# Reuse of expert 0's split weights for its second pass: weight loads, hi/lo splits and their semaphore counts across SP, ACT, DVE and PE

A Trainium2 kernel in raw Bass, reviewed for correctness before it was run.

## The reference

~~~python
import numpy as np
import jax
import jax.numpy as jnp
def _softmax(x, axis=-1):
    return jax.nn.softmax(x, axis=axis)
def _gelu(x):
    return jax.nn.gelu(x, approximate=True)
def _silu(x):
    return jax.nn.silu(x)
def _sigmoid(x):
    return jax.nn.sigmoid(x)
def _layernorm(x, axis=-1, eps=1e-05):
    m = jnp.mean(x, axis=axis, keepdims=True)
    v = jnp.var(x, axis=axis, keepdims=True)
    return (x - m) / jnp.sqrt(v + eps)
def _scatter_add(tgt, idx, src, axis=0):
    return tgt.at[idx].add(src)
def _segment_sum(src, seg, n):
    return jax.ops.segment_sum(src, seg, n)
kernel_name = 'mk_flamingo_gated_d1_seqx_r2_0bf9e9'
def setup_inputs(seed: int=0):
    np.random.seed(seed)
    _w = jnp.asarray
    def _rec_inputs():
        import jax
        import jax.numpy as jnp
        _rk = jax.random.key(seed)
        x = 7.22e-05 + 1 * jax.random.normal(jax.random.fold_in(_rk, 1), (16, 256, 1024), jnp.float32)
        _lenS = 256 - jax.random.randint(jax.random.fold_in(_rk, 7), (16,), 0, max(1, 256 // 4) + 1, jnp.int32)
        _lenS2 = 256 - jax.random.randint(jax.random.fold_in(_rk, 8), (16,), 0, max(1, 256 // 4) + 1, jnp.int32)
        _ctx_512P = jax.random.normal(jax.random.fold_in(_rk, 11), (16, 16, 256), jnp.float32)
        _ctx_512c = jax.random.dirichlet(jax.random.fold_in(_rk, 511), 0.3 * jnp.ones((16,), jnp.float32), (16, 256))
        _ctx_512t = jnp.einsum('bsk,bkd->bsd', _ctx_512c, _ctx_512P)
        _ctx_512t = _ctx_512t * jax.lax.rsqrt(jnp.mean(jnp.square(_ctx_512t)) + 1e-12) * 0.953939
        ctx_512 = -0.000514642 + 1.00011 * (_ctx_512t + 0.3 * jax.random.normal(jax.random.fold_in(_rk, 611), (16, 256, 256), jnp.float32))
        _g = jax.random.normal(jax.random.fold_in(_rk, 9001), (2, 1), jnp.float32)
        _g = jnp.sign(_g) * jnp.maximum(jnp.abs(_g), 1.0) + (_g == 0) * 1.0
        g_xattn = _g[0]
        g_ffn = _g[1]
        return (x, ctx_512, g_xattn, g_ffn)
    x, ctx_512, g_xattn, g_ffn = _rec_inputs()
    def _L0_xattn_setup():
        import jax, jax.numpy as jnp
        import numpy as np
        B, S, E = (2, 1024, 1024)
        QH, KVH = (32, 8)
        D = E // QH
        G = QH // KVH
        DROPOUT = 1.0
        key = jax.random.key(seed)
        k1, k2, k3 = jax.random.split(key, 3)
        q = jax.random.normal(k1, (B, S, E), dtype=jnp.float32)
        k = jax.random.normal(k2, (B, S, E // G), dtype=jnp.float32)
        v = jax.random.normal(k3, (B, S, E // G), dtype=jnp.float32)
        return {'q': q, 'k': k, 'v': v}
    _L0_xattn_all = _L0_xattn_setup()
    _L0_xattn_in = {k: v for k, v in _L0_xattn_all.items() if k in ()}
    del _L0_xattn_all
    def _L0_ffn_setup():
        import jax, jax.numpy as jnp
        import numpy as np
        B, S, H = (2, 512, 1024)
        I = 512
        E = 32
        Z = 32
        K = 8
        SCALE = 1.5
        CAP = 512
        EPS = 1e-20
        def _moe_forward(x, w_cls, bias, w_gate_up, w_down):
            T = x.shape[0] * x.shape[1]
            xf = x.reshape(T, H)
            logits = xf.astype(jnp.float32) @ w_cls.T
            scores = jax.nn.softmax(logits, axis=-1)
            _, topk_idx = jax.lax.top_k(scores + bias[None, :], K)
            w = jnp.take_along_axis(scores, topk_idx, axis=-1)
            w = w / (w.sum(-1, keepdims=True) + EPS) * SCALE
            routed = topk_idx < E
            w_r = jnp.where(routed, w, 0.0)
            w_z = jnp.where(routed, 0.0, w)
            N = T * K
            flat_ids = jnp.where(routed, topk_idx, E).reshape(-1)
            x_exp = jnp.repeat(xf, K, axis=0)
            order = jnp.argsort(flat_ids)
            ids_s = flat_ids[order]
            counts = jax.ops.segment_sum(jnp.ones(N, jnp.int32), flat_ids, num_segments=E + 1)
            starts = jnp.cumsum(counts) - counts
            pos = jnp.arange(N) - starts[ids_s]
            buf = jnp.zeros((E, CAP, H), xf.dtype).at[ids_s, pos].set(x_exp[order], mode='drop')
            gu = jnp.einsum('ech,ehf->ecf', buf, w_gate_up)
            g, u = jnp.split(gu, 2, axis=-1)
            act = jax.nn.silu(g) * u
            y = jnp.einsum('eci,eih->ech', act, w_down)
            valid = (ids_s < E) & (pos < CAP)
            y_tok = jnp.where(valid[:, None], y[jnp.clip(ids_s, 0, E - 1), jnp.clip(pos, 0, CAP - 1)], 0.0)
            y_exp = jnp.zeros((N, H), xf.dtype).at[order].set(y_tok).reshape(T, K, H)
            routed_out = jnp.einsum('tk,tkh->th', w_r, y_exp)
            out = routed_out * (1.0 + w_z.sum(-1, keepdims=True))
            return out.reshape(x.shape)
        key = jax.random.key(seed)
        ks = jax.random.split(key, 5)
        x = jax.random.normal(ks[0], (B, S, H), jnp.float32)
        w_cls = jax.random.normal(ks[1], (E + Z, H), jnp.float32) / np.float32(np.sqrt(H))
        bias = jax.random.normal(ks[2], (E + Z,), jnp.float32) * 0.02
        w_gate_up = jax.random.normal(ks[3], (E, H, 2 * I), jnp.float32) * 0.02
        w_down = jax.random.normal(ks[4], (E, I, H), jnp.float32) * 0.02
        return {'x': x, 'w_cls': w_cls, 'bias': bias, 'w_gate_up': w_gate_up, 'w_down': w_down}
    _L0_ffn_all = _L0_ffn_setup()
    _L0_ffn_in = {k: v for k, v in _L0_ffn_all.items() if k in ('w_cls', 'bias', 'w_gate_up', 'w_down')}
    del _L0_ffn_all
    return {'x': x, 'ctx_512': ctx_512, 'g_xattn': g_xattn, 'g_ffn': g_ffn, 'L0_ffn_w_cls': _L0_ffn_in['w_cls'], 'L0_ffn_bias': _L0_ffn_in['bias'], 'L0_ffn_w_gate_up': _L0_ffn_in['w_gate_up'], 'L0_ffn_w_down': _L0_ffn_in['w_down']}
def reference(x, ctx_512, g_xattn, g_ffn, L0_ffn_w_cls, L0_ffn_bias, L0_ffn_w_gate_up, L0_ffn_w_down):
    import jax
    import jax.numpy as jnp
    def _L0_xattn_ref(q, k, v):
        import jax, jax.numpy as jnp
        import numpy as np
        B, S, E = (2, 1024, 1024)
        QH, KVH = (32, 8)
        D = E // QH
        G = QH // KVH
        DROPOUT = 1.0
        b, s, _ = q.shape
        qh = q.reshape(b, s, KVH, G, D).transpose(0, 2, 3, 1, 4)
        kh = k.reshape(b, s, KVH, D).transpose(0, 2, 1, 3)
        vh = v.reshape(b, s, KVH, D).transpose(0, 2, 1, 3)
        scale = 1.0 / jnp.sqrt(jnp.float32(D))
        scores = jnp.einsum('bkgsd,bktd->bkgst', qh, kh) * scale
        attn = jax.nn.softmax(scores, axis=-1) / DROPOUT
        out = jnp.einsum('bkgst,bktd->bkgsd', attn, vh)
        return out.transpose(0, 3, 1, 2, 4).reshape(b, s, E)
    def _L0_ffn_ref(x, w_cls, bias, w_gate_up, w_down):
        import jax, jax.numpy as jnp
        import numpy as np
        B, S, H = (2, 512, 1024)
        I = 512
        E = 32
        Z = 32
        K = 8
        SCALE = 1.5
        CAP = 512
        EPS = 1e-20
        def _moe_forward(x, w_cls, bias, w_gate_up, w_down):
            T = x.shape[0] * x.shape[1]
            xf = x.reshape(T, H)
            logits = xf.astype(jnp.float32) @ w_cls.T
            scores = jax.nn.softmax(logits, axis=-1)
            _, topk_idx = jax.lax.top_k(scores + bias[None, :], K)
            w = jnp.take_along_axis(scores, topk_idx, axis=-1)
            w = w / (w.sum(-1, keepdims=True) + EPS) * SCALE
            routed = topk_idx < E
            w_r = jnp.where(routed, w, 0.0)
            w_z = jnp.where(routed, 0.0, w)
            N = T * K
            flat_ids = jnp.where(routed, topk_idx, E).reshape(-1)
            x_exp = jnp.repeat(xf, K, axis=0)
            order = jnp.argsort(flat_ids)
            ids_s = flat_ids[order]
            counts = jax.ops.segment_sum(jnp.ones(N, jnp.int32), flat_ids, num_segments=E + 1)
            starts = jnp.cumsum(counts) - counts
            pos = jnp.arange(N) - starts[ids_s]
            buf = jnp.zeros((E, CAP, H), xf.dtype).at[ids_s, pos].set(x_exp[order], mode='drop')
            gu = jnp.einsum('ech,ehf->ecf', buf, w_gate_up)
            g, u = jnp.split(gu, 2, axis=-1)
            act = jax.nn.silu(g) * u
            y = jnp.einsum('eci,eih->ech', act, w_down)
            valid = (ids_s < E) & (pos < CAP)
            y_tok = jnp.where(valid[:, None], y[jnp.clip(ids_s, 0, E - 1), jnp.clip(pos, 0, CAP - 1)], 0.0)
            y_exp = jnp.zeros((N, H), xf.dtype).at[order].set(y_tok).reshape(T, K, H)
            routed_out = jnp.einsum('tk,tkh->th', w_r, y_exp)
            out = routed_out * (1.0 + w_z.sum(-1, keepdims=True))
            return out.reshape(x.shape)
        return _moe_forward(x, w_cls, bias, w_gate_up, w_down)
    x = x + jnp.tanh(g_xattn[0]) * _L0_xattn_ref(_layernorm(x, axis=-1), ctx_512, ctx_512)
    x = x + jnp.tanh(g_ffn[0]) * _L0_ffn_ref(_layernorm(x, axis=-1), L0_ffn_w_cls, L0_ffn_bias, L0_ffn_w_gate_up, L0_ffn_w_down)
    return x
_drawn_inputs = setup_inputs
def setup_inputs(seed=0):
    import zlib
    import numpy as np
    out = dict(_drawn_inputs(seed))
    spreads = {}
    factors = {}
    for name, (base, spread) in spreads.items():
        noise = np.random.default_rng([zlib.crc32(name.encode()), seed]).standard_normal(out[name].shape)
        drawn = base * np.exp(spread * noise) if base else spread * noise
        out[name] = jnp.asarray(drawn.astype(out[name].dtype))
    for name, factor in factors.items():
        out[name] = (out[name] * factor).astype(out[name].dtype)
    return out
~~~

## The kernel before

This version passed the check below.

Parts that the change does not touch are left out, as marked.

~~~python
from contextlib import ExitStack
import concourse.bass as bass
from concourse import mybir
F32 = mybir.dt.float32
F16 = mybir.dt.float16
I32 = mybir.dt.int32
U32 = mybir.dt.uint32
ALU = mybir.AluOpType
ACT = mybir.ActivationFunctionType
AXX = mybir.AxisListType.X
P = 128
D = 32
G = 4
KV = 8
NH = G * KV
S = 256
T2 = S // P
H = NH * D
KB = H // P
NROUTED = 32
NALL = 64
TOPK = 8
CAP = 512
CT = CAP // P
UP_COLUMNS = {1: P, 2: 7 * P // 4, 3: 3 * P, 4: CAP}
FF = 512
FB = FF // P
ROUTE_SCALE = 1.5
LN_EPS = 1e-5
ROUTE_EPS = 1e-20
XS_SCALE = 64.0
C_SCALE = 16.0
W_SCALE = 256.0
A_SCALE = 32.0
M_SCALE = 32768.0
VW = 2 * D
NO_SLOT = float(1 << 20)
FILLS = ["M1", "Q0", "L", "Q1", "M0", "Q2", "C", "Q3"]
Q_SLOT = {3: 0, 4: 1, 6: 2}
CHUNKS = FB + 2
HALF = 1024
BLOCK_ORDER = (1, 2, 3, 0)
Y_BANK = (4, 0, 2, 4)
FREE = 2
Y_FREE = 8
LATE_BATCHES = 4
# ... lines 47 to 57 left out
def gated_block_kernel(nc, x, ctx_512, g_xattn, g_ffn, w_cls, bias, w_gate_up, w_down, out, nb=16, ne=NROUTED):
# ... lines 59 to 67 left out
    pairs = nc.dram_tensor("pairs", [ntok, 2 * H], F16).ap()
    lists = nc.dram_tensor("lists", [(NROUTED + 1) * CAP, 2], I32).ap()
# ... lines 70 to 72 left out
    with ExitStack() as whole:
        stack = [whole]
        def sb(name, shape, dt=F32):
            return stack[-1].enter_context(nc.sbuf_tensor(name, shape, dt))
        def sem(name):
            return whole.enter_context(nc.semaphore(name))
        psum = whole.enter_context(nc.psum_tensor("psum", [P, 8, 512], F32))
# ... lines 80 to 83 left out
        nothing = sb("nothing", [P, 1])
        xgt = sb("xgt", [P, 2, KB, CAP], F16)
        gslots = sb("gslots", [P, 2, CT, 2], I32)
        slots = sb("slots", [P, 2, CT, 2], I32)
# ... lines 88 to 105 left out
        xs = sb("xs", [P, T2, 2, H], F16)
        xt = sb("xt", [P, T2, 2, KB, P], F16)
        mx = sb("mx", [P, T2, NH])
        mpair = sb("mpair", [P, 2, T2, 2, NH // 2], F16)
        mneg = sb("mneg", [P, T2, NH // 2])
        mrow = sb("mrow", [32, 2, S], F16)
        wc = sb("wc", [P, KB, 2, NALL], F16)
        stats = sb("stats", [P, 2, T2, 2, 6])
        mv = sb("mv", [P, 2, T2, 2])
# ... lines 115 to 169 left out
        wraw = sb("wraw", [P, CHUNKS, 2048])
        wgu = sb("wgu", [P, FB, 2, 2, HALF], F16)
        sg = sb("sg", [P, 2, CAP])
        a32 = sb("a32", [P, 2, CAP])
# ... lines 174 to 182 left out
        X_BANK = (5, 7)
# ... lines 184 to 197 left out
        lists_out = [sem("lists_out0"), sem("lists_out1")]
        w_in = [sem(f"w_in{i}") for i in range(CHUNKS)]
        slots_in = [sem("slots_in0"), sem("slots_in1")]
        gslots_in = [sem("gslots_in0"), sem("gslots_in1")]
# ... lines 202 to 237 left out
        first_out = sem("first_out")
        wgu_hi, wgu_lo = sem("wgu_hi"), sem("wgu_lo")
        wdn_hi, wdn_lo = sem("wdn_hi"), sem("wdn_lo")
        gt_full, gt_free = sem("gt_full"), sem("gt_free")
        gu_full = sem("gu_full")
# ... lines 243 to 294 left out
        def on_pool(b):
            return not (isinstance(b, int) and b >= nb - 3)
        def apart(b):
            return isinstance(b, int) and b >= nb - 2
        def is_first(b):
            return isinstance(b, int) and b == 0
        def loops2(eng, step):
            step(0, 0, False)
            step(1, 1, False)
            trips = (nq - 4) // 2
            with eng.Fori(0, trips) as i:
                step(2 * i + 2, 0, False)
                step(2 * i + 3, 1, False)
            for e in range(2 * trips + 2, nq):
                step(e, e % 2, e == nq - 1)
        def weights_of(e):
            return 0 if is_first(e) else e - 1
        def first_wait(eng):
            for c in range(CT):
                eng.wait_ge(first_in[c], 16)
        block = whole.enter_context(nc.Block())
        @block.sync
        def _(sp):
            sp.dma_start(x1[:], x_v[0]).then_inc(x1_in, 16)
            sp.dma_start(wcraw, w_cls).then_inc(small_in, 16)
            sp.dma_start(gates[:, 0:1], g_xattn.rearrange("(a b) -> a b", a=1).to_broadcast([P, 1])).then_inc(small_in, 16)
            sp.dma_start(gates[:, 1:2], g_ffn.rearrange("(a b) -> a b", a=1).to_broadcast([P, 1])).then_inc(small_in, 16)
            sp.dma_start(bias_b[:], bias.rearrange("(a b) -> a b", a=1).to_broadcast([P, NALL])).then_inc(small_in, 16)
            sp.wait_ge(consts, 1)
            sp.dma_start(lists_all, empty[:].rearrange("p a w -> p (a w)")).then_inc(lists_set, 16)
            def load_x(b):
                sp.wait_ge(xq_ready, 2 * b)
                sp.dma_start(x1[:], x_v[b]).then_inc(x1_in, 16)
            def load_c(b):
                if not is_first(b):
# ... lines 330 to 385 left out
            def step(b, par):
# ... lines 387 to 391 left out
                if at_step(b, nb):
                    sp.wait_ge(t_full, 32 * nb)
                    for i in range(FB, CHUNKS):
                        weights(0, i)
                if on(b, 1):
                    turn_k(b + 1, 1 - par, 1)
# ... lines 398 to 417 left out
                if at_step(b, nb - 1):
# ... lines 419 to 422 left out
                    for i in range(FB):
                        weights(0, i)
                if on(b, 3) and not at_step(b, -1):
                    load_x(b + 3)
                if on(b, 2):
                    if at_step(b, -2):
                        turn_k(b + 2, par, 0)
                        q_high_rows(b + 2, par, 0)
                        q_low_rows(b + 2, par, 0)
                    elif not at_step(b, -1):
                        turn_k(b + 2, par, 0)
                        q_rows(b + 2, par, 0)
                if on(b, 1) and not at_step(b, -1):
                    maxima_rows(b + 1, 1 - par, 0)
                if on(b, 3):
                    load_c(b + 3)
                if on(b, -1):
                    turn_x(b - 1, 0)
                    turn_x(b - 1, 1)
                    store_pairs(b - 1)
            def weights(e, i):
                if not is_first(e):
                    if i < FB:
                        sp.wait_ge(wgu_lo, 2 * FB * (e - 1) + 2 * (i + 1))
                    else:
                        sp.wait_ge(wdn_lo, 2 * (e - 1) + i - FB + 1)
                if i < FB:
                    for h in range(2):
                        sp.dma_start(wraw[:, i, h * HALF:(h + 1) * HALF].rearrange("p (k f) -> p k f", k=KB),
                                     gu_v[weights_of(e)][:, :, h, i * P:(i + 1) * P]).then_inc(w_in[i], 16)
                else:
                    for h in range(2):
                        sp.dma_start(wraw[:, i, h * 1024:(h + 1) * 1024].rearrange("p (k f) -> p k f", k=FB // 2),
                                     dn_v[weights_of(e)][:, 2 * h:2 * h + 2, (i - FB) * 512:(i - FB + 1) * 512]).then_inc(w_in[i], 16)
            def get_gslots(e, par):
                if isinstance(e, int) and e == 2:
                    first_wait(sp)
                elif not (isinstance(e, int) and e < 2):
                    sp.wait_ge(gathered, 16 * CT * (e - 2))
                sp.dma_start(gslots[:, par], lists_v[e]).then_inc(gslots_in[par], 16)
            load_c(0)
            for b in range(-2, nb + 3):
                step(b, b % 2)
            def step2(e, par, last):
                if is_first(e):
                    for i in range(CHUNKS):
                        weights(1, i)
                    for half_out in lists_out:
                        sp.wait_ge(half_out, 8 * T2 * TOPK * (nb - 2))
                    sp.wait_ge(first_out, 2 * 16 * T2)
                    get_gslots(1, 1)
                    sp.dma_start(slots[:, 1], lists_v[1]).then_inc(slots_in[1], 16)
                    for half_out in lists_out:
                        sp.wait_ge(half_out, 8 * T2 * TOPK * nb)
                    get_gslots(2, 0)
                    return
                if not last:
                    for i in (0, 1, 2):
                        weights(e + 1, i)
                if not isinstance(e, int) or e + 2 < nq:
                    get_gslots(e + 2, par)
                if not last:
                    for i in (3, FB, FB + 1):
                        weights(e + 1, i)
            loops2(sp, step2)
            sp.wait_ge(added, 16 * CT * nq)
        @block.gpsimd
        def _(pool):
            def const(ins):
                ins.then_inc(pool_order, 1)
                pool_n[0] += 1
                pool.wait_ge(pool_order, pool_n[0])
            pool_n = [0]
            const(pool.iota(empty[:], pattern=[[0, (NROUTED + 1) * CT], [0, 2]], base=int(NO_SLOT), channel_multiplier=0))
            pool.memset(ident[:], 0.0).then_inc(consts, 1)
            pool.wait_ge(consts, 1)
            const(pool.affine_select(out=ident[:], in_=ident[:], compare_op=ALU.not_equal, fill=1.0, base=0,
                                     pattern=[[-1, P]], channel_multiplier=1))
            const(pool.memset(ones[:], 1.0))
# ... lines 502 to 572 left out
            def entries(b, par):
# ... lines 574 to 579 left out
                pool.tensor_scalar(token[:], token[:], float(S), None, ALU.add).then_inc(entry_ready, 1)
            def scatter(b, par, first, last, after=None):
                if b == 0 and first == 0:
                    pool.wait_ge(lists_set, 16)
                pool.wait_ge(entry_ready, b + 1)
                if after is not None:
                    pool.wait_ge(v_full, after)
                for n in range(first, last):
                    pool.indirect_dma_start(
                        out=lists, out_offset=bass.IndirectOffsetOnAxis(ap=dest[:, par, n:n + 1].bitcast(U32), axis=0),
                        in_=entry[:, par, n, :], in_offset=None, bounds_check=(NROUTED + 1) * CAP - 1,
                        oob_is_err=False).then_inc(lists_out[par], 16)
            def scatter_first(b):
                pool.wait_ge(first_ready, b - nb + 3)
                for t in range(T2):
                    pool.indirect_dma_start(
                        out=lists, out_offset=bass.IndirectOffsetOnAxis(ap=dest0[:, b % 2, t:t + 1].bitcast(U32), axis=0),
                        in_=entry0[:, b % 2, t, :], in_offset=None, bounds_check=(NROUTED + 1) * CAP - 1,
                        oob_is_err=False).then_inc(first_out, 16)
# ... lines 599 to 604 left out
            def gather_rows(e, par):
                rows = cut * S if is_first(e) else ntok
                for c in range(CT):
                    pool.indirect_dma_start(
                        out=xg[:, c].rearrange("p a h -> p (a h)"), out_offset=None, in_=pairs[0:rows],
                        in_offset=bass.IndirectOffsetOnAxis(ap=gslots[:, par, c, 0:1].bitcast(U32), axis=0),
                        bounds_check=rows - 1, oob_is_err=False).then_inc(first_in[c] if is_first(e) else gathered, 16)
            SHARE = (0, 0, 3, 3, 2, 3, 1, 2)
            LATE = (0, 0, 3, 3, 3, 3, 4, 0)
# ... lines 614 to 666 left out
            def gather_none():
# ... lines 668 to 670 left out
                gather_rows(nq, nq % 2)
            def add(e, par, last):
                pool.wait_ge(slots_in[par], 8 * e + 16 if par == 0 else 8 * (e + 1))
                if not is_first(e):
                    pool.wait_ge(added, 16 * CT * e)
                for i, c in enumerate(BLOCK_ORDER):
                    pool.wait_ge(y_free, 8 * e + 2 * (i + 1) + Y_FREE)
                    carry_wait((CT + 1) * e + i + 2 - (max(0, e + 3 - nq) if isinstance(e, int) else 0))
                    pool.indirect_dma_start(
                        out=o_rows, out_offset=bass.IndirectOffsetOnAxis(ap=slots[:, par, c, 0:1].bitcast(U32), axis=0),
                        in_=ys[:, par, c, :], in_offset=None, bounds_check=ntok - 1, oob_is_err=False,
                        compute_op=ALU.add).then_inc(added, 16)
            def step2(e, par, last):
                if not isinstance(e, int) or e + 2 < nq:
                    gather(e + 2, par)
                if last:
                    gather_none()
                add(e, par, last)
            scatter(nb - 2, nb % 2, 12, T2 * TOPK)
            gather(1, 1)
# ... lines 691 to 696 left out
        def _(act):
# ... lines 698 to 751 left out
                                   scale=1.0 / (XS_SCALE * W_SCALE)).then_inc(lexp_ready, 1)
            def exps(b, kv, tt):
                u = (2 * kv + tt) % 8
                if tt == 0 and not (is_first(b) and kv < 4):
                    act.wait_ge(v_full, 8 * b + kv - 3)
                for pr in range(2):
                    act.wait_ge(t_full, 32 * b + 4 * kv + 2 * tt + pr + 1)
                    act.activation(prob[:, u, 512 * pr:512 * pr + 512], ps_t[:, pr], ACT.Exp,
                                   scale=1.0 / (XS_SCALE * C_SCALE * float(D) ** 0.5)).then_inc(t_free, 1)
            def take_heads(b, kv):
                n = 8 * b + kv
                act.wait_ge(v_full, n + 1)
                if not (isinstance(n, int) and n < 2):
                    act.wait_ge(o_full, n - 1)
                act.activation(ot[:, kv % 2], ps_v, ACT.Copy).then_inc(v_free, 1)
            def gu_hi(e, j, h):
                n = FB * e + j
                act.wait_ge(w_in[j], 32 * (e + 1))
                if not (isinstance(n, int) and n < FB):
                    act.wait_ge(gu_full, 2 * (n - FB) + h + 1)
                act.activation(wgu[:, j, h, 0], wraw[:, j, h * HALF:(h + 1) * HALF], ACT.Copy,
                               scale=W_SCALE).then_inc(wgu_hi, 1)
            def dn_hi(e, n2):
                act.wait_ge(w_in[FB + n2], 32 * (e + 1))
                if not is_first(e):
                    act.wait_ge(y_full, 8 * e)
                act.activation(wdn[:, n2, 0], wraw[:, FB + n2], ACT.Copy, scale=W_SCALE).then_inc(wdn_hi, 1)
            def silu(e, j):
                n = FB * e + j
                act.wait_ge(gu_full, 2 * n + 1)
                act.wait_ge(a32_ready, n - 1 + FREE)
                act.activation(sg[:, j % 2], ps_gu[:, j % 2, 0], ACT.Silu, scale=1.0 / (XS_SCALE * W_SCALE)).then_inc(sg_ready, 1)
            def act_hi(e, j):
                n = FB * e + j
                act.wait_ge(a32_ready, n + 1 + FREE)
                if not is_first(e) and j == 0:
                    act.wait_ge(y_full, 8 * e)
                act.activation(apair[:, 0, j], a32[:, j % 2], ACT.Copy).then_inc(ahi_ready, 1)
            def y_out(e, par, i, n2):
                c = BLOCK_ORDER[i]
                act.wait_ge(y_full, 8 * e + 2 * i + n2 + 1)
                if not (isinstance(e, int) and e < 2) and i == 0 and n2 == 0:
                    act.wait_ge(added, 16 * CT * (e - 1))
                act.activation(ys[:, par, c, n2 * 512:(n2 + 1) * 512], psum[:, Y_BANK[i] + n2, :], ACT.Copy,
                               scale=slots[:, par, c, 1:2].bitcast(F32)).then_inc(y_free, 1)
            def step(b, par):
                for kv in range(KV):
# ... lines 799 to 821 left out
                    if kv < 2 and at_step(b, nb):
                        gu_hi(0, 0, kv)
                    if kv < 2 and on(b, -1):
                        take_heads(b - 1, kv + KV - 2)
                    if kv == 1 and at_step(b, nb):
                        router_exp(b - 2)
                        for h in range(2, 8):
                            gu_hi(0, h // 2, h % 2)
                    if kv >= 2 and on(b, 0):
                        take_heads(b, kv - 2)
# ... lines 832 to 837 left out
                    if kv == 3 and at_step(b, nb + 1):
# ... lines 839 to 841 left out
                        act.wait_ge(x2_ready, nb)
                        dn_hi(0, 0)
                        act_hi(0, 1)
                    if kv == 4 and on(b, -2) and not at_step(b, nb):
# ... lines 846 to 855 left out
            TAKES = ((0, 0), (0, 1), (1, 1), (2, 1))
            def take_second(u):
                c, part = u // 2, u % 2
                act.wait_ge(gt_full, 8 + u + 1)
                act.activation(xgt[:, part, :, c * P:(c + 1) * P],
                               ps_g16[u % 2].rearrange("p (k t) -> p k t", k=KB), ACT.Copy).then_inc(gt_free, 1)
            def get_slots(e, par):
                act.wait_ge(added, 16 * CT * (e - 1))
                if isinstance(e, int) and e == 2:
                    for half_out in lists_out:
                        act.wait_ge(half_out, 8 * T2 * TOPK * nb)
                act.dma_start(slots[:, par], lists_v[e]).then_inc(slots_in[par], 16)
            def step2(e, par, last):
                if is_first(e):
                    silu(0, 2)
                    act_hi(0, 2)
                    dn_hi(0, 1)
                else:
                    silu(e, 0)
                    gu_hi(e, 3, 0)
                    act_hi(e, 0)
                    gu_hi(e, 3, 1)
                    for j in (1, 2):
                        silu(e, j)
                        dn_hi(e, j - 1)
                        act_hi(e, j)
                silu(e, 3)
                act_hi(e, 3)
                act.wait_ge(slots_in[par], 8 * e + 16 if par == 0 else 8 * (e + 1))
                if is_first(e):
                    act.wait_ge(x2_out, 16 * nb)
                    act.wait_ge(pairs_out, 16 * nb)
                for i in range(CT):
                    for n2 in range(2):
                        if is_first(e) and (i, n2) == (CT - 1, 1):
                            for u in range(4, 8):
                                take_second(u)
                        y_out(e, par, i, n2)
                        if is_first(e) and (i, n2) in TAKES:
                            take_second(TAKES.index((i, n2)))
                        if i == 0 and not last:
                            gu_hi(e + 1, 0, n2)
                    if i < 2 and not last:
                        gu_hi(e + 1, 1, i)
                if not last:
                    if not is_first(e):
                        get_slots(e + 1, 1 - par)
                    gu_hi(e + 1, 2, 0)
                    gu_hi(e + 1, 2, 1)
            loops2(act, step2)
        @block.vector
        def _(dve):
            setup = Tally(dve, dve_order)
            def link(ins, tally):
                tally.add(ins)
                tally.wait()
            dve.wait_ge(consts, 2)
            dve.memset(spare[:, 0:1], 0.0).then_inc(a32_ready, FREE)
            dve.memset(spare[:, 1:2], 0.0).then_inc(gt_free, FREE)
            def constants():
                dve.wait_ge(setup_act, 2)
                dve.tensor_copy(tg_at[:], tgate[:, 0:1]).then_inc(setup_dve, 1)
                dve.tensor_scalar(tg_ff[:], tgate[:, 1:2], ROUTE_SCALE / (A_SCALE * W_SCALE), None, ALU.mult).then_inc(setup_dve, 1)
                dve.scalar_tensor_tensor(out=wcpair[:, 1, :], in0=wcraw, scalar=W_SCALE, in1=wcpair[:, 0, :],
                                         op0=ALU.mult, op1=ALU.subtract).then_inc(setup_dve, 1)
            def router_rows():
                for u in range(2):
                    dve.wait_ge(wc_t, u + 1)
                    dve.tensor_copy(wc[:, :, u, :], ps_w16[:, 0:KB * NALL].rearrange("p (k e) -> p k e", k=KB)).then_inc(setup_dve, 1)
                dve.wait_ge(setup_dve, 5)
            def carry_wait(tally):
# ... lines 927 to 1067 left out
                if not (isinstance(b, int) and b < 2):
                    dve.wait_ge(lists_out[par], 8 * T2 * TOPK * (b - par))
                tally.add(dve.tensor_scalar(dest[:, par], picked[:, 0], NO_SLOT, None, ALU.add))
                tally.add(dve.tensor_copy(entry[:, par, :, 1].bitcast(F32), picked[:, 1]))
                link(dve.tensor_copy(entry[:, par, :, 0], token[:].rearrange("p t k -> p (t k)")), tally)
                dve.tensor_scalar(token[:], token[:], float(S), None, ALU.add).then_inc(entry_ready, 1)
                dve.wait_ge(entry_ready, b + 1)
            N_A, N_OUT, N_R1, N_R2, N_W, N_R3 = 7, 1, 7, 26, 9, 8
            def own(b):
                return (N_A * on(b, 2) + N_OUT * (3 * on(b, -1) + 5 * on(b, 0))
                        + N_R1 * on(b, -1) + (N_R2 - N_W * on_pool(b - 2)) * on(b, -2) + N_R3 * (on(b, -3) and early(b))
                        + 4 * (on(b, -2) and apart(b - 2)) + 2 * at_step(b, cut + 1))
            def orders(b):
                if isinstance(b, int):
                    return sum(own(i) for i in range(-2, b))
                return orders(3) + own(3) * (b - 3)
            def gu_lo(e, j, h):
                dve.wait_ge(wgu_hi, 2 * FB * e + 2 * j + h + 1)
                dve.scalar_tensor_tensor(out=wgu[:, j, h, 1], in0=wraw[:, j, h * HALF:(h + 1) * HALF], scalar=W_SCALE,
                                         in1=wgu[:, j, h, 0], op0=ALU.mult, op1=ALU.subtract).then_inc(wgu_lo, 1)
            def dn_lo(e, n2):
                dve.wait_ge(wdn_hi, 2 * e + n2 + 1)
                dve.scalar_tensor_tensor(out=wdn[:, n2, 1], in0=wraw[:, FB + n2], scalar=W_SCALE, in1=wdn[:, n2, 0],
                                         op0=ALU.mult, op1=ALU.subtract).then_inc(wdn_lo, 1)
            def take_t(e, u):
                c, part = u // 2, u % 2
                dve.wait_ge(gt_full, 8 * e + u + 1)
                dve.tensor_copy(xgt[:, part, :, c * P:(c + 1) * P],
                                (ps_early16 if is_first(e) else ps_g16)[u % 2].rearrange("p (k t) -> p k t", k=KB)).then_inc(gt_free, 1)
            def gate_up(e, j):
                n = FB * e + j
                dve.wait_ge(gu_full, 2 * n + 2)
                dve.wait_ge(sg_ready, n + 1)
                if not (isinstance(n, int) and n < 2):
                    dve.wait_ge(alo_ready, n - 1)
                dve.scalar_tensor_tensor(out=a32[:, j % 2], in0=ps_gu[:, j % 2, 1],
                                         scalar=A_SCALE / (XS_SCALE * W_SCALE), in1=sg[:, j % 2],
                                         op0=ALU.mult, op1=ALU.mult).then_inc(a32_ready, 1)
            def act_lo(e, j):
# ... lines 1107 to 1109 left out
            def step(b, par):
# ... lines 1111 to 1116 left out
                for kv in range(KV):
# ... lines 1118 to 1135 left out
                    if kv == 7 and at_step(b, nb):
                        low_x(b - 1, 1)
                        gu_lo(0, 1, 1)
                        router_w(b - 2, tally)
                        gate_up(0, 0)
                        gu_lo(0, 2, 0)
                        act_lo(0, 0)
                    if kv == 7 and at_step(b, nb + 1):
# ... lines 1144 to 1166 left out
                    if kv == 1 and at_step(b, nb):
                        gu_lo(0, 0, 0)
                        router_a(b - 2, tally)
                    if kv == 2 and on(b, -1):
                        residual(b - 1, tally)
                    if kv == 2 and at_step(b, nb):
                        gu_lo(0, 0, 1)
                    if kv == 3 and on(b, -1):
                        stats_x(b - 1, 1, tally)
# ... lines 1176 to 1179 left out
                    if kv == 5 and at_step(b, nb):
                        gu_lo(0, 1, 0)
                    if kv == 6 and on(b, -1) or kv == 7 and on(b, -1) and not at_step(b, nb):
                        low_x(b - 1, kv - 6)
# ... lines 1184 to 1186 left out
                    if kv == 2 and at_step(b, nb + 1):
                        gu_lo(0, 2, 1)
                        gate_up(0, 1)
                        act_lo(0, 1)
                    if kv == 6 and at_step(b, nb + 1):
                        gu_lo(0, 3, 0)
                        gu_lo(0, 3, 1)
                tally.close(own(b))
            loops(dve, step, mybir.EngineType.DVE)
            dve.wait_ge(x_free[x_bank("C", nb + 1)], before("C", nb + 1) + 1)
            dve.tensor_copy(filled[:, 2:], carry[0:1, 1:]).then_inc(filled_set, 1)
            dve.tensor_scalar(filled[:, 1:2], carry[0:1, 0:1], float(CAP), before_cut[:], ALU.min, ALU.subtract).then_inc(filled_set, 1)
            def step2(e, par, last):
                if is_first(e):
                    dn_lo(0, 0)
                    dn_lo(0, 1)
                else:
                    gate_up(e, 0)
                    gu_lo(e, 3, 0)
                    act_lo(e, 0)
                    gu_lo(e, 3, 1)
                    for j in (1, 2):
                        gate_up(e, j)
                        act_lo(e, j)
                        dn_lo(e, j - 1)
                gate_up(e, 3)
                act_lo(e, 3)
                if is_first(e):
                    for h in range(6):
                        gu_lo(1, h // 2, h % 2)
                    return
                if not last:
                    take_t(e + 1, 0)
                    take_t(e + 1, 1)
                    gu_lo(e + 1, 0, 0)
                    take_t(e + 1, 2)
                    gu_lo(e + 1, 0, 1)
                    take_t(e + 1, 3)
                    gu_lo(e + 1, 1, 0)
                    take_t(e + 1, 4)
                    take_t(e + 1, 5)
                    gu_lo(e + 1, 1, 1)
                    take_t(e + 1, 6)
                    take_t(e + 1, 7)
                    gu_lo(e + 1, 2, 0)
                    gu_lo(e + 1, 2, 1)
                else:
                    dve.memset(spare[:, 1:2], 0.0).then_inc(gt_free, FREE)
            loops2(dve, step2)
        @block.tensor
        def _(pe):
            pe.wait_ge(consts, 2)
            def router_rows():
                pe.wait_ge(setup_act, 2)
                pe.wait_ge(setup_dve, 3)
                for u in range(2):
                    if u:
                        pe.wait_ge(setup_dve, 4)
                    for k in range(KB):
                        mm = pe.transpose(ps_w16[:, k * NALL:(k + 1) * NALL], wcpair[:, u, k * P:(k + 1) * P], ident[0:NALL, 0:NALL])
                    mm.then_inc(wc_t, 1)
# ... lines 1248 to 1317 left out
            def logits(b):
                take_bank("L", b + 2)
                px = ps_x[x_bank("L", b + 2)]
                for t in range(T2):
                    pe.wait_ge(xt_in[t], 16 * (b + 1))
                    for part in range(2):
                        for k in range(KB):
                            mm = pe.matmul(px[:, t * 2 * NALL:(t + 1) * 2 * NALL], xt[:, t, part, k, :],
                                           wc[:, k].rearrange("p a e -> p (a e)"), start=(part == 0 and k == 0),
                                           stop=(part == 1 and k == KB - 1))
                mm.then_inc(x_full, 1)
            def counts(b):
# ... lines 1330 to 1339 left out
            def t_rows(e, u, skipped=0):
# ... lines 1341 to 1347 left out
                pe.wait_ge(gt_free, 8 * e + u - 1 + FREE)
                for k in range(KB):
                    mm = pe.transpose((ps_early16 if is_first(e) else ps_g16)[u % 2][:, k * P:(k + 1) * P], xg[:, c, part, k * P:(k + 1) * P], ident[:])
                mm.then_inc(gt_full, 1 + 2 * skipped)
# ... lines 1352 to 1380 left out
                        m_transpose(b, 1)
                    if kv == (1 if at_step(b, nb) else 3) and on(b, -2) and not at_step(b, nb + 1):
                        logits(b - 2)
                    if kv == 5 and on(b, 1):
                        m_transpose(b + 1, 0)
                    if kv == 6 and on(b, -2) and not early(b):
                        counts(b - 2)
                    if kv == 7 and on(b, 2):
                        q_transpose(b + 2, 3)
                    if kv == 7 and at_step(b, -2):
                        router_rows()
                    if kv == 7 and at_step(b, -1):
                        pe.wait_ge(setup_dve, 5)
                    if kv >= 4 and at_step(b, nb - 1):
                        t_rows(0, 2 * (kv - 4))
                        t_rows(0, 2 * (kv - 4) + 1)
            TERMS = ((0, 0), (0, 1), (1, 0))
            def up_half(n, s, w, nt, h):
                pe.wait_ge(wgu_lo, 2 * n + h + 1)
                for k in range(KB):
                    for a, c in TERMS:
                        mm = pe.matmul(ps_gu[:, s, h, 0:UP_COLUMNS[nt]], w[:, a, k, :], xgt[:, c, k, 0:UP_COLUMNS[nt]],
                                       start=(k == 0 and (a, c) == (0, 0)), stop=(k == KB - 1 and a == 1))
                mm.then_inc(gu_full, 1)
            def up(e, n, s, j, nt):
                pe.wait_ge(gt_free, 8 * e + 2 * nt + FREE)
                pe.wait_ge(a32_ready, n - 1 + FREE)
                pe.wait_ge(y_free, 8 * e - 4 + 2 * s + Y_FREE)
                for h in range(2):
                    up_half(n, s, wgu[:, bass.ds(j, 1), h].rearrange("p j a (k f) -> p (j a) k f", k=KB), nt, h)
            def up_first(j, nt):
                pe.wait_ge(gt_free, 2 * nt + FREE)
                pe.wait_ge(a32_ready, j - 1 + FREE)
                for h in range(2):
                    up_half(j, j % 2, wgu[:, j, h].rearrange("p a (k f) -> p a k f", k=KB), nt, h)
                    if (j, h) == (1, 0):
                        counts(nb - 2)
                    if (j, h) == (1, 1):
                        logits(nb - 1)
                    if (j, h) == (2, 1):
                        counts(nb - 1)
            def down_part(c, n2, k):
                i = BLOCK_ORDER.index(c)
                w = wdn[:, n2].rearrange("p a (k h) -> p a k h", k=FB)
                for a, o in ((0, 0), (1, 0), (0, 1)):
                    mm = pe.matmul(psum[:, Y_BANK[i] + n2, :], apair[:, o, k, c * P:(c + 1) * P], w[:, a, k, :],
                                   start=(k == 0 and (a, o) == (0, 0)), stop=(k == FB - 1 and o == 1))
                return mm
            def down(e, c, skipped):
                i = BLOCK_ORDER.index(c)
                pe.wait_ge(wdn_lo, 2 * e + 2)
                pe.wait_ge(alo_ready, FB * e + FB - 1)
                if i > 0:
                    pe.wait_ge(a32_ready, FB * e + FB - 2 + i + FREE)
                for ks in (range(FB - 1), range(FB - 1, FB)):
                    for n2 in range(2):
                        if FB - 1 in ks:
                            pe.wait_ge(alo_ready, FB * e + FB)
                        elif i == 0:
                            pe.wait_ge(y_free, 8 * e + n2 - 1 + Y_FREE)
                        for k in ks:
                            mm = down_part(c, n2, k)
                        if FB - 1 in ks:
                            mm.then_inc(y_full, 1 + 2 * skipped * n2)
            def products(e, nt):
                if is_first(e):
                    for j in range(FB):
                        up_first(j, nt)
                    pe.wait_ge(x_free[0], before("C", nb + 1) + 1 if x_bank("C", nb + 1) == 0 else before("L", nb + 1) + 1)
                    pe.wait_ge(x_free[1], before("C", nb + 1) + 1 if x_bank("C", nb + 1) == 1 else before("L", nb + 1) + 1)
                    pe.wait_ge(o_free, 8 * nb)
                else:
                    with pe.Fori(0, FB // 2) as jj:
                        for s in range(2):
                            up(e, FB * e + 2 * jj + s, s, 2 * jj + s, nt)
                for c in range(1, nt):
                    down(e, c, CT - nt if c == nt - 1 else 0)
                if nt == 1:
                    pe.wait_ge(y_free, 8 * e + Y_FREE)
                    pe.matmul(psum[:, Y_BANK[0] + 1, 0:1], ident[:], ident[:, 0:1], start=True, stop=True).then_inc(y_full, 2 * (CT - 1))
            def closing(e):
                pe.wait_ge(wdn_lo, 2 * e + 2)
                for u in (0, 1):
                    t_rows(e + 1, u)
                pe.wait_ge(y_free, 8 * e + 1 + Y_FREE)
                for k in range(FB):
                    pe.wait_ge(alo_ready, FB * e + k + 1)
                    mm = down_part(0, 0, k)
                    if k < 2:
                        t_rows(e + 1, 2 + k)
                mm.then_inc(y_full, 1)
            def opening(e, nt):
                pe.wait_ge(y_free, 8 * ((nq if e is None else e) - 1) + 2 + Y_FREE)
                for k in range(FB):
                    mm = down_part(0, 1, k)
                    if k == 0 and e is not None and nt <= 2:
                        mm.then_inc(gt_full, 4)
                    if k + 4 < 2 * nt:
                        t_rows(e, k + 4, CT - nt if k + 5 == 2 * nt else 0)
                mm.then_inc(y_full, 1)
            def body(e, nt):
                if not is_first(e):
                    opening(e, nt)
                products(e, nt)
            def step2(e):
                n = pe.value_load(filled[0:1, bass.ds(e, 1)], min_val=0, max_val=ntok)
                with pe.If(n > UP_COLUMNS[2]):
                    with pe.If(n > UP_COLUMNS[3]):
# ... lines 1489 to 1505 left out
_INS = ['x', 'ctx_512', 'g_xattn', 'g_ffn', 'L0_ffn_w_cls', 'L0_ffn_bias', 'L0_ffn_w_gate_up', 'L0_ffn_w_down']
_OUTS = [((16, 256, 1024), 'float32')]
def kernel(**inputs):
# ... lines 1509 to 1514 left out
    for name in _INS:
        a = _np.ascontiguousarray(inputs[name])
        arrays[f"in_{name}_dram"] = a
        args.append(nc.dram_tensor(f"in_{name}_dram", a.shape, _mybir.dt.from_np(a.dtype), kind="ExternalInput").ap())
    for i, (shape, dtype) in enumerate(_OUTS):
        dt = _mybir.dt.from_np(_np.dtype(dtype))
        args.append(nc.dram_tensor(f"out_{i}_dram", shape, dt, kind="ExternalOutput").ap())
# ... lines 1522 to 1525 left out
~~~

## The change

Entries 0 and 1 both multiply by expert 0, since `weights_of(e)` is 0 for either one. The change stops loading and splitting those weights a second time: the loads, the ACT high halves and the DVE low halves are skipped, and entry 1 multiplies with the `wgu` and `wdn` that entry 0 left. SP uses the freed time to fetch expert 1 while entry 0 runs. Every count on `w_in`, `wgu_hi`, `wgu_lo`, `wdn_hi` and `wdn_lo` is re-based from the entry to the drawn weight set, `weights_of(e)`.

~~~diff
--- before.py
+++ after.py
@@ -308,8 +308,10 @@
             for e in range(2 * trips + 2, nq):
                 step(e, e % 2, e == nq - 1)
         def weights_of(e):
             return 0 if is_first(e) else e - 1
+        def is_kept(e):
+            return isinstance(e, int) and e == 1
         def first_wait(eng):
             for c in range(CT):
                 eng.wait_ge(first_in[c], 16)
         block = whole.enter_context(nc.Block())
@@ -442,11 +444,11 @@
                     store_pairs(b - 1)
             def weights(e, i):
                 if not is_first(e):
                     if i < FB:
-                        sp.wait_ge(wgu_lo, 2 * FB * (e - 1) + 2 * (i + 1))
+                        sp.wait_ge(wgu_lo, 2 * FB * (weights_of(e) - 1) + 2 * (i + 1))
                     else:
-                        sp.wait_ge(wdn_lo, 2 * (e - 1) + i - FB + 1)
+                        sp.wait_ge(wdn_lo, 2 * (weights_of(e) - 1) + i - FB + 1)
                 if i < FB:
                     for h in range(2):
                         sp.dma_start(wraw[:, i, h * HALF:(h + 1) * HALF].rearrange("p (k f) -> p k f", k=KB),
                                      gu_v[weights_of(e)][:, :, h, i * P:(i + 1) * P]).then_inc(w_in[i], 16)
@@ -465,9 +467,9 @@
                 step(b, b % 2)
             def step2(e, par, last):
                 if is_first(e):
                     for i in range(CHUNKS):
-                        weights(1, i)
+                        weights(2, i)
                     for half_out in lists_out:
                         sp.wait_ge(half_out, 8 * T2 * TOPK * (nb - 2))
                     sp.wait_ge(first_out, 2 * 16 * T2)
                     get_gslots(1, 1)
@@ -475,14 +477,14 @@
                     for half_out in lists_out:
                         sp.wait_ge(half_out, 8 * T2 * TOPK * nb)
                     get_gslots(2, 0)
                     return
-                if not last:
+                if not last and not is_kept(e):
                     for i in (0, 1, 2):
                         weights(e + 1, i)
                 if not isinstance(e, int) or e + 2 < nq:
                     get_gslots(e + 2, par)
-                if not last:
+                if not last and not is_kept(e):
                     for i in (3, FB, FB + 1):
                         weights(e + 1, i)
             loops2(sp, step2)
             sp.wait_ge(added, 16 * CT * nq)
@@ -765,15 +767,15 @@
                     act.wait_ge(o_full, n - 1)
                 act.activation(ot[:, kv % 2], ps_v, ACT.Copy).then_inc(v_free, 1)
             def gu_hi(e, j, h):
                 n = FB * e + j
-                act.wait_ge(w_in[j], 32 * (e + 1))
+                act.wait_ge(w_in[j], 32 * (weights_of(e) + 1))
                 if not (isinstance(n, int) and n < FB):
                     act.wait_ge(gu_full, 2 * (n - FB) + h + 1)
                 act.activation(wgu[:, j, h, 0], wraw[:, j, h * HALF:(h + 1) * HALF], ACT.Copy,
                                scale=W_SCALE).then_inc(wgu_hi, 1)
             def dn_hi(e, n2):
-                act.wait_ge(w_in[FB + n2], 32 * (e + 1))
+                act.wait_ge(w_in[FB + n2], 32 * (weights_of(e) + 1))
                 if not is_first(e):
                     act.wait_ge(y_full, 8 * e)
                 act.activation(wdn[:, n2, 0], wraw[:, FB + n2], ACT.Copy, scale=W_SCALE).then_inc(wdn_hi, 1)
             def silu(e, j):
@@ -871,14 +873,17 @@
                     act_hi(0, 2)
                     dn_hi(0, 1)
                 else:
                     silu(e, 0)
-                    gu_hi(e, 3, 0)
+                    if not is_kept(e):
+                        gu_hi(e, 3, 0)
                     act_hi(e, 0)
-                    gu_hi(e, 3, 1)
+                    if not is_kept(e):
+                        gu_hi(e, 3, 1)
                     for j in (1, 2):
                         silu(e, j)
-                        dn_hi(e, j - 1)
+                        if not is_kept(e):
+                            dn_hi(e, j - 1)
                         act_hi(e, j)
                 silu(e, 3)
                 act_hi(e, 3)
                 act.wait_ge(slots_in[par], 8 * e + 16 if par == 0 else 8 * (e + 1))
@@ -892,17 +897,17 @@
                                 take_second(u)
                         y_out(e, par, i, n2)
                         if is_first(e) and (i, n2) in TAKES:
                             take_second(TAKES.index((i, n2)))
-                        if i == 0 and not last:
+                        if i == 0 and not last and not is_first(e):
                             gu_hi(e + 1, 0, n2)
-                    if i < 2 and not last:
+                    if i < 2 and not last and not is_first(e):
                         gu_hi(e + 1, 1, i)
                 if not last:
                     if not is_first(e):
                         get_slots(e + 1, 1 - par)
-                    gu_hi(e + 1, 2, 0)
-                    gu_hi(e + 1, 2, 1)
+                        gu_hi(e + 1, 2, 0)
+                        gu_hi(e + 1, 2, 1)
             loops2(act, step2)
         @block.vector
         def _(dve):
             setup = Tally(dve, dve_order)
@@ -1081,13 +1086,13 @@
                 if isinstance(b, int):
                     return sum(own(i) for i in range(-2, b))
                 return orders(3) + own(3) * (b - 3)
             def gu_lo(e, j, h):
-                dve.wait_ge(wgu_hi, 2 * FB * e + 2 * j + h + 1)
+                dve.wait_ge(wgu_hi, 2 * FB * weights_of(e) + 2 * j + h + 1)
                 dve.scalar_tensor_tensor(out=wgu[:, j, h, 1], in0=wraw[:, j, h * HALF:(h + 1) * HALF], scalar=W_SCALE,
                                          in1=wgu[:, j, h, 0], op0=ALU.mult, op1=ALU.subtract).then_inc(wgu_lo, 1)
             def dn_lo(e, n2):
-                dve.wait_ge(wdn_hi, 2 * e + n2 + 1)
+                dve.wait_ge(wdn_hi, 2 * weights_of(e) + n2 + 1)
                 dve.scalar_tensor_tensor(out=wdn[:, n2, 1], in0=wraw[:, FB + n2], scalar=W_SCALE, in1=wdn[:, n2, 0],
                                          op0=ALU.mult, op1=ALU.subtract).then_inc(wdn_lo, 1)
             def take_t(e, u):
                 c, part = u // 2, u % 2
@@ -1201,20 +1206,21 @@
                     dn_lo(0, 0)
                     dn_lo(0, 1)
                 else:
                     gate_up(e, 0)
-                    gu_lo(e, 3, 0)
+                    if not is_kept(e):
+                        gu_lo(e, 3, 0)
                     act_lo(e, 0)
-                    gu_lo(e, 3, 1)
+                    if not is_kept(e):
+                        gu_lo(e, 3, 1)
                     for j in (1, 2):
                         gate_up(e, j)
                         act_lo(e, j)
-                        dn_lo(e, j - 1)
+                        if not is_kept(e):
+                            dn_lo(e, j - 1)
                 gate_up(e, 3)
                 act_lo(e, 3)
                 if is_first(e):
-                    for h in range(6):
-                        gu_lo(1, h // 2, h % 2)
                     return
                 if not last:
                     take_t(e + 1, 0)
                     take_t(e + 1, 1)
@@ -1394,10 +1400,10 @@
                     if kv >= 4 and at_step(b, nb - 1):
                         t_rows(0, 2 * (kv - 4))
                         t_rows(0, 2 * (kv - 4) + 1)
             TERMS = ((0, 0), (0, 1), (1, 0))
-            def up_half(n, s, w, nt, h):
-                pe.wait_ge(wgu_lo, 2 * n + h + 1)
+            def up_half(n, s, w, nt, h, drawn):
+                pe.wait_ge(wgu_lo, drawn + h + 1)
                 for k in range(KB):
                     for a, c in TERMS:
                         mm = pe.matmul(ps_gu[:, s, h, 0:UP_COLUMNS[nt]], w[:, a, k, :], xgt[:, c, k, 0:UP_COLUMNS[nt]],
                                        start=(k == 0 and (a, c) == (0, 0)), stop=(k == KB - 1 and a == 1))
@@ -1406,14 +1412,14 @@
                 pe.wait_ge(gt_free, 8 * e + 2 * nt + FREE)
                 pe.wait_ge(a32_ready, n - 1 + FREE)
                 pe.wait_ge(y_free, 8 * e - 4 + 2 * s + Y_FREE)
                 for h in range(2):
-                    up_half(n, s, wgu[:, bass.ds(j, 1), h].rearrange("p j a (k f) -> p (j a) k f", k=KB), nt, h)
+                    up_half(n, s, wgu[:, bass.ds(j, 1), h].rearrange("p j a (k f) -> p (j a) k f", k=KB), nt, h, 2 * (n - FB))
             def up_first(j, nt):
                 pe.wait_ge(gt_free, 2 * nt + FREE)
                 pe.wait_ge(a32_ready, j - 1 + FREE)
                 for h in range(2):
-                    up_half(j, j % 2, wgu[:, j, h].rearrange("p a (k f) -> p a k f", k=KB), nt, h)
+                    up_half(j, j % 2, wgu[:, j, h].rearrange("p a (k f) -> p a k f", k=KB), nt, h, 2 * j)
                     if (j, h) == (1, 0):
                         counts(nb - 2)
                     if (j, h) == (1, 1):
                         logits(nb - 1)
@@ -1427,9 +1433,9 @@
                                    start=(k == 0 and (a, o) == (0, 0)), stop=(k == FB - 1 and o == 1))
                 return mm
             def down(e, c, skipped):
                 i = BLOCK_ORDER.index(c)
-                pe.wait_ge(wdn_lo, 2 * e + 2)
+                pe.wait_ge(wdn_lo, 2 * weights_of(e) + 2)
                 pe.wait_ge(alo_ready, FB * e + FB - 1)
                 if i > 0:
                     pe.wait_ge(a32_ready, FB * e + FB - 2 + i + FREE)
                 for ks in (range(FB - 1), range(FB - 1, FB)):
@@ -1458,9 +1464,9 @@
                 if nt == 1:
                     pe.wait_ge(y_free, 8 * e + Y_FREE)
                     pe.matmul(psum[:, Y_BANK[0] + 1, 0:1], ident[:], ident[:, 0:1], start=True, stop=True).then_inc(y_full, 2 * (CT - 1))
             def closing(e):
-                pe.wait_ge(wdn_lo, 2 * e + 2)
+                pe.wait_ge(wdn_lo, 2 * weights_of(e) + 2)
                 for u in (0, 1):
                     t_rows(e + 1, u)
                 pe.wait_ge(y_free, 8 * e + 1 + Y_FREE)
                 for k in range(FB):
~~~

## The check

The check is the build for the chip, then a run in the instruction-level simulator with its race detector on. The run must end, and the outputs must be finite and agree with the reference within bounds. The ways it can end:

A. it passes
B. a data race: two accesses to the same memory (SBUF, PSUM or DRAM) that nothing orders, a PSUM bank conflict among them
C. a semaphore race: a wait that different increments can meet, or an increment or clear that is not ordered with a wait and can change what the wait sees
D. deadlock or hang: instructions wait on each other for ever, whether the build finds the cycle, the simulator stops, or the run times out
E. NaN or inf turns up in an output or on the way
F. wrong values: finite, but they differ from the reference by more than the check allows
G. a read of memory that was never written or still holds another tile's data, or an access out of bounds
H. the build refuses the kernel: no space, an operand or instruction that the hardware rules do not allow, or a check of the builder such as low-precision accumulation
I. the chip stops the program with an error

## The review, before the run

Weight sets are now drawn for entries 0, 2, 3, and so on, so entry e ≥ 2 uses set e−1. Counts that follow sets must use `weights_of(e)`. Counts that follow entries (`gu_full`, `y_full`, `a32_ready`, `alo_ready`, `gt_free`, `y_free`) must stay as they were.

**`wraw` and `w_in`.** SP issues `weights(2, i)` in `step2(0)`.
- It waits `wgu_lo` ≥ 8·0+2(i+1), or `wdn_lo` ≥ 1 and 2. These are the numbers `weights(1, i)` had before, so no new cycle forms.
- Set 0's low halves are done reading the chunk by then. The ACT reads precede them through `wgu_hi`.
- `w_in[i]` reaches 64, and `gu_hi(2, j, h)` waits 32·(1+1) = 64. The source is `gu_v[1]`, which is the right expert.
- `weights(3, 0)` waits 8·1+2 = 10, which `gu_lo(2, 0, 1)` supplies in DVE `step2(1)`.

**`wgu` overwritten while entry 1 reads it (highest risk).** `gu_hi(2, j, h)` still waits `gu_full` ≥ 2(n−FB)+h+1 with n = 8+j, which is 8+2j+h+1. That is exactly entry 1's `up_half` for (j, h). `gu_lo(2, j, h)` follows at `wgu_hi` ≥ 8+2j+h+1. ACT emits set 1 in the order (0,0), (0,1), (1,0), (1,1), (2,0), (2,1), then (3,0), (3,1), so each count names its own half.

**`wgu_lo` on PE.** `up` passes `2 * (n - FB)`, which is 2j for entry 1 (already met) and 8+2j for entry 2. `up_first` passes 2j. Both callers supply the new argument.

**`wdn`.** `dn_hi(2, n2)` waits `y_full` ≥ 16. That includes the part of entry 1's block 0 that `opening(2)` finishes. `dn_lo(2, n2)` waits `wdn_hi` ≥ 3 and 4. `down` and `closing` wait 2, 2, 4 for entries 0, 1, 2.

**Ordering that the removed instructions used to give.** This deserves the least trust.
- DVE used to end `step2(0)` behind ACT's `gu_hi(1, 2, 1)`, which follows `take_second(7)`. Both engines increment `gt_free`, so `take_t(2, 0)` must not run ahead of `take_second(7)`. It still cannot: `gate_up(1, 3)` waits `sg_ready` ≥ 8, which comes from `silu(1, 3)`, later in ACT order than every `take_second`.
- PE may start `up(1, 0)` earlier. Banks 0 and 1 are still held by `y_free` ≥ 12 (four `y_out`s of entry 0) and `a32_ready` ≥ 5 (`gate_up(0, 2)`). For s = 1 the numbers are 14 and 6.
- `down(1, …)` loses its real wait on `wdn_lo`. It keeps `alo_ready` ≥ 7 and 8, `a32_ready` ≥ 9, 10 and 11 for i = 1, 2, 3, and `y_free` for block i = 0.
- `act_hi(1, 0)` keeps its own `y_full` ≥ 8, so `apair` did not depend on the skipped `dn_hi`.
- SP reaches `get_gslots(3, 1)` sooner. It waits `gathered` ≥ 64, entry 1's four gathers, which are the last readers of `gslots[:, 1]`. The list writes were already waited for in `step2(0)`. The code of `gather` is not shown. However, `xg` is a single buffer, so entry 2's gathers must follow entry 1's transposes and cannot supply part of the 64.

**Liveness.** ACT, DVE and PE lose waits in entries 0 and 1 and gain none. In entry 1, `silu`, `gate_up`, `act_hi` and `act_lo` alternate as in other entries. Entry 2's first six halves run in `step2(1)` and its last two in `step2(2)`, on ACT and DVE alike.

**Loop forms.** `is_kept` and `is_first` are false for a register, so the `Fori` bodies emit the ordinary path. `e - 1` is an affine expression like those already used.

**Numerics and layout.** Entry 1 reads the same bits it would have recomputed, through unchanged views. No tensor, shape or dtype changes, and nothing shown writes `wgu` or `wdn` except the four split helpers.

What remains is hidden code that might wait on these five semaphores by entry index. No shown line outside the edited ones does.

Chances: A 92%, B 2%, C 1.5%, D 2%, E 0.3%, F 1.2%, G 0.4%, H 0.5%, I 0.1%.

Forecast: A

## The result

The version passed the check. It also gave the right result on a Trainium2 chip.

## Which parts matter

Each of these was run through the same check:

- the change without its part at lines 1085 to 1207 (from `dve.wait_ge(wgu_hi, 2 * FB * e + 2 * j + h + 1)`) of the kernel before: deadlocked ("DeadlockException: Deadlock detected! / simulate(): machine quiescent with 9 timeline(s) still parked — deadlock: /   core 0 I-14184: parked on SemWait { wait: SyncWait { sync_type: semaphore, id: 181, ant_name: Some("a32_ready"), wait_mode: sem_ge_reg, wait_value: None, wait_reg: Some("PE_tmp_14180") }, receive_overhead_ns: 12 }")

## Why

The weight sets are now drawn for entries 0, 2, 3 and so on. Entry 1 reuses set 0, and the counts that follow sets are based on the set: through `weights_of(e)`, or in `up` through `2 * (n - FB)`. Counts that follow entries keep their old numbers.

**The DVE side, settled by a run.** The part at lines 1085 to 1207 covers the re-based waits in `gu_lo` and `dn_lo`, and the `is_kept` guards on `gu_lo(e, 3, 0)` and `gu_lo(e, 3, 1)`. Without it the kernel deadlocked, and counting shows how.
- DVE in `step2(1)` runs `gate_up(1, 0)` and then `gu_lo(1, 3, 0)`. The old wait is `wgu_hi` ≥ 8 + 6 + 0 + 1 = 15. `gate_up(1, 1)` comes later in DVE order.
- ACT has given `wgu_hi` 8 from set 0. It runs `act_hi(1, 1)` before any `gu_hi(2, ...)`, and `act_hi(1, 1)` waits `a32_ready` ≥ 5 + 1 + FREE = 8. `a32_ready` stands at 2 + 4 + 1 = 7.
- PE passes `up` for n = 6, which needs 7, and parks at n = 7, which needs 8.

So DVE waits for ACT, and ACT and PE wait for a `gate_up` that lies behind DVE's own wait. The message names `a32_ready` with a register wait on PE. That agrees with `up` inside its `Fori`, though the message prints no value and no trip.

Each half of that part looks necessary alone (not run). With the guards but the old waits, `gu_lo(2, 0, 0)` would ask for `wgu_hi` ≥ 17 where its own high half makes it 9. With the new waits but no guards, `gu_lo(1, 3, 0)` would wait for 7, which is already met. It would then read `wraw` beside the load of set 1 and push `wgu_lo` two too high.

**`wgu` reused by set 1.** Entry 1 reads set 0's halves on PE. `act.wait_ge(gu_full, 2 * (n - FB) + h + 1)` with n = 8 + j asks for 8 + 2j + h + 1, which is entry 1's own (j, h) product. Re-basing this wait to the weight set as well would have asked only for entry 0's product (not run).

**PE's reads.** `up` passes `2 * (n - FB)`: 2j for entry 1, already met, and 8 + 2j for entry 2. Leaving `2 * n` would have made entry 1 wait for set 1, whose split stands behind entry 1's own work (not run).

**`wraw`.** `weights(2, i)` waits `wgu_lo` ≥ 2(i + 1), or `wdn_lo` ≥ 1 and 2, so set 0's low halves are done. `gu_hi(2, j, h)` waits `w_in[j]` ≥ 64. The old `32 * (e + 1)` would have asked for 96, a load that SP issues only after set 1 is split (not run).

**`wdn`.** `dn_hi(2, n2)` waits `y_full` ≥ 16, the end of entry 1's last block in `opening(2)`. `down` and `closing` wait 2, 2 and 4 for entries 0, 1 and 2.

**Order that the removed splits gave.** `take_t(2, 0)` still follows `take_second(7)` through `gate_up(1, 3)`, which waits `sg_ready` ≥ 8 from `silu(1, 3)`.

The evidence does not settle which of the other re-based lines is needed, since only one part was left out. The left-out lines, among them `gather` and PE's outer loop, were not traced.

## On a chip

The DMA page of the Trainium skill warns that a later DMA can fill an earlier one's count. By the code, the two halves of a chunk share `w_in[i]`, ACT waits for all 32, and the next set's load is issued only after the previous split; the chip run gave the right result.

## The review in hindsight

The forecast was right. What decided it was the division at the start, that counts which follow sets "must use `weights_of(e)`" and counts which follow entries stay, then carried through `wgu`, `wgu_lo`, `wdn` and `w_in` with numbers. The deadlock of the left-out part agrees with this division on DVE, though that part held the re-based waits and two of the skips together, so the run does not separate them.

There is one real flaw. The review says that `down` keeps "`a32_ready` ≥ 9, 10 and 11 for i = 1, 2, 3". `for c in range(1, nt)` calls `down` with c = 1, 2, 3 at most, and `BLOCK_ORDER = (1, 2, 3, 0)` makes these i = 0, 1, 2. Block 0, with i = 3, goes through `closing` and `opening`. A wait for 11 could not be met in entry 1, since `a32_ready` ends that entry at 2 + 8 = 10, so the number taken at its word should have raised an alarm. The conclusion about `down` still stands.

## What to carry to other kernels

When a loop trip stops producing something and reuses the previous product, divide the semaphores into those that count products and those that count trips. Re-base the first kind at every producer and consumer, and leave the second kind alone where every trip still gives the same increments. Skip the same instructions on each engine: here, the change without a part of its DVE side, old counts and unskipped splits together, deadlocked. Then look for any order that the removed instructions supplied as a side effect.
